# Raw Bass attention block (group norm, softmax attention, residual): ordering of the GpSimd prologue ahead of the reciprocal standard deviation

A Trainium2 kernel in raw Bass, reviewed for correctness before it was run.

## The reference

~~~python
import numpy as np
import jax
import jax.numpy as jnp
def _softmax(x, axis=-1):
    return jax.nn.softmax(x, axis=axis)
def _gelu(x):
    return jax.nn.gelu(x, approximate=True)
def _silu(x):
    return jax.nn.silu(x)
def _sigmoid(x):
    return jax.nn.sigmoid(x)
def _layernorm(x, axis=-1, eps=1e-05):
    m = jnp.mean(x, axis=axis, keepdims=True)
    v = jnp.var(x, axis=axis, keepdims=True)
    return (x - m) / jnp.sqrt(v + eps)
def _scatter_add(tgt, idx, src, axis=0):
    return tgt.at[idx].add(src)
def _segment_sum(src, seg, n):
    return jax.ops.segment_sum(src, seg, n)
kernel_name = 'mk_conv_seq_d1_conv_nhwc128_r2_e515cf'
def setup_inputs(seed: int=0):
    np.random.seed(seed)
    _w = jnp.asarray
    def _rec_inputs():
        import jax
        import jax.numpy as jnp
        _gk = jax.random.key(seed)
        x = -0.0002928 + 1 * jax.random.normal(jax.random.fold_in(_gk, 1), (8, 32, 32, 64), jnp.float32)
        return x
    x = _rec_inputs()
    def _L0_conv_setup():
        import jax, jax.numpy as jnp
        import numpy as np
        GROUPS = 8
        EPS = 1e-05
        def group_norm(x, gamma, beta):
            B, H, W, C = x.shape
            g = GROUPS
            xg = x.reshape(B, H, W, g, C // g)
            mean = jnp.mean(xg, axis=(1, 2, 4), keepdims=True)
            var = jnp.var(xg, axis=(1, 2, 4), keepdims=True)
            xg = (xg - mean) / jnp.sqrt(var + EPS)
            return gamma * xg.reshape(B, H, W, C) + beta
        key = jax.random.key(seed)
        ks = jax.random.split(key, 6)
        B, H, W, C = (8, 32, 32, 64)
        s = 1.0 / np.sqrt(C)
        return {'x': jax.random.normal(ks[0], (B, H, W, C), jnp.float32), 'gamma': jnp.ones((C,), jnp.float32), 'beta': jnp.zeros((C,), jnp.float32), 'wq': jax.random.normal(ks[1], (C, C), jnp.float32) * s, 'bq': jnp.zeros((C,), jnp.float32), 'wk': jax.random.normal(ks[2], (C, C), jnp.float32) * s, 'bk': jnp.zeros((C,), jnp.float32), 'wv': jax.random.normal(ks[3], (C, C), jnp.float32) * s, 'bv': jnp.zeros((C,), jnp.float32), 'wp': jax.random.normal(ks[4], (C, C), jnp.float32) * s, 'bp': jnp.zeros((C,), jnp.float32)}
    _L0_conv_all = _L0_conv_setup()
    _L0_conv_in = {k: v for k, v in _L0_conv_all.items() if k in ('gamma', 'beta', 'wq', 'bq', 'wk', 'bk', 'wv', 'bv', 'wp', 'bp')}
    del _L0_conv_all
    return {'x': x, 'L0_conv_gamma': _L0_conv_in['gamma'], 'L0_conv_beta': _L0_conv_in['beta'], 'L0_conv_wq': _L0_conv_in['wq'], 'L0_conv_bq': _L0_conv_in['bq'], 'L0_conv_wk': _L0_conv_in['wk'], 'L0_conv_bk': _L0_conv_in['bk'], 'L0_conv_wv': _L0_conv_in['wv'], 'L0_conv_bv': _L0_conv_in['bv'], 'L0_conv_wp': _L0_conv_in['wp'], 'L0_conv_bp': _L0_conv_in['bp']}
def reference(x, L0_conv_gamma, L0_conv_beta, L0_conv_wq, L0_conv_bq, L0_conv_wk, L0_conv_bk, L0_conv_wv, L0_conv_bv, L0_conv_wp, L0_conv_bp):
    import jax
    import jax.numpy as jnp
    def _L0_conv_ref(x, gamma, beta, wq, bq, wk, bk, wv, bv, wp, bp):
        import jax, jax.numpy as jnp
        import numpy as np
        GROUPS = 8
        EPS = 1e-05
        def group_norm(x, gamma, beta):
            B, H, W, C = x.shape
            g = GROUPS
            xg = x.reshape(B, H, W, g, C // g)
            mean = jnp.mean(xg, axis=(1, 2, 4), keepdims=True)
            var = jnp.var(xg, axis=(1, 2, 4), keepdims=True)
            xg = (xg - mean) / jnp.sqrt(var + EPS)
            return gamma * xg.reshape(B, H, W, C) + beta
        B, H, W, C = x.shape
        scale = jnp.asarray(C, jnp.float32) ** (-0.5)
        xn = group_norm(x, gamma, beta)
        N = H * W
        xf = xn.reshape(B, N, C)
        q = xf @ wq + bq
        k = xf @ wk + bk
        v = xf @ wv + bv
        attn = jnp.einsum('bnc,bmc->bnm', q, k) * scale
        attn = jax.nn.softmax(attn, axis=-1)
        out = jnp.einsum('bnm,bmc->bnc', attn, v)
        out = out @ wp + bp
        return (xf + out).reshape(B, H, W, C)
    def _gn(v, G=32, eps=1e-05):
        B_, H_, W_, C_ = v.shape
        g = v.reshape(B_, H_, W_, G, C_ // G)
        m = jnp.mean(g, axis=(1, 2, 4), keepdims=True)
        s = jnp.var(g, axis=(1, 2, 4), keepdims=True)
        return ((g - m) / jnp.sqrt(s + eps)).reshape(v.shape)
    def _ln_c(v, eps=1e-06):
        m = jnp.mean(v, axis=-1, keepdims=True)
        s = jnp.var(v, axis=-1, keepdims=True)
        return (v - m) / jnp.sqrt(s + eps)
    def _ln_t(v, eps=1e-05):
        m = jnp.mean(v, axis=-1, keepdims=True)
        s = jnp.var(v, axis=-1, keepdims=True)
        return (v - m) / jnp.sqrt(s + eps)
    def _to_tokens(v):
        B_, H_, W_, C_ = v.shape
        return v.reshape(B_, H_ * W_, C_)
    def _from_tokens(t, like):
        return t.reshape(like.shape)
    x = _L0_conv_ref(x, L0_conv_gamma, L0_conv_beta, L0_conv_wq, L0_conv_bq, L0_conv_wk, L0_conv_bk, L0_conv_wv, L0_conv_bv, L0_conv_wp, L0_conv_bp)
    return x
_drawn_inputs = setup_inputs
def setup_inputs(seed=0):
    import zlib
    import numpy as np
    out = dict(_drawn_inputs(seed))
    spreads = {'L0_conv_gamma': (1.0, 0.2),
     'L0_conv_beta': (0.0, 0.1),
     'L0_conv_bq': (0.0, 0.562),
     'L0_conv_bk': (0.0, 0.8),
     'L0_conv_bv': (0.0, 0.1),
     'L0_conv_bp': (0.0, 0.1)}
    factors = {}
    for name, (base, spread) in spreads.items():
        noise = np.random.default_rng([zlib.crc32(name.encode()), seed]).standard_normal(out[name].shape)
        drawn = base * np.exp(spread * noise) if base else spread * noise
        out[name] = jnp.asarray(drawn.astype(out[name].dtype))
    for name, factor in factors.items():
        out[name] = (out[name] * factor).astype(out[name].dtype)
    return out
~~~

## The kernel before

This version failed with a data race:

~~~text
RaceCondition: Serialization hazard (Pool instruction with Q7 core 0 writing SBUF partitions 64-79 then Pool instruction with Q7 core 4 writing SBUF partitions 64-79): the earlier instruction is Pool instruction #7 and engine Pool is only synchronized with Pool instructions through #5 when the current instruction issues; two Q7 cores both reading, or both writing, the same 16 SBUF partitions at the same time can corrupt data and hang the Pool engine (seen on trn2 hardware). Make the Pool engine wait for the earlier instruction's completion before it issues the current one.
Earlier instruction:
I-184 :  PL Memset out=[dt.float32@keys_guard1_set+65536:[[1024, 1], [1, 1024]]] mode=Const constant=3212836864  update:S[guard_done]++1
Current instruction:
I-186 :  PL TensorTensor wait:S[var_done]>=1 out=[dt.float32@rstd_set:[[1, 128], [1, 1]]] in=[dt.float32@var_eps_set:[[1, 128], [1, 1]], dt.float32@minus_half_set:[[1, 128], [1, 1]]] op=AluOpType.pow  update:S[rstd_done]++1
~~~

~~~python
import numpy as np
import concourse.bass as bass
from concourse import mybir
from contextlib import ExitStack
def attention_block(nc, x, beta, bv, bp, packed_in, out):
    fp32 = mybir.dt.float32
    fp32r = mybir.dt.float32r
    ALU = mybir.AluOpType
    ACT = mybir.ActivationFunctionType
    AX = mybir.AxisListType
    BATCH, HEIGHT, WIDTH, C = x.shape
    PIXELS = HEIGHT * WIDTH
    P = 128
    T = PIXELS // P
    HALF = PIXELS // 2
    PAIRS = T // 2
    SCALE = float(C) ** -0.5
    EPS = 1e-5
    E_RING = 4
    RSTD_AT = 4
    DMA = 16
    MOVES = 6
    x_nat = x.rearrange("b h w c -> b (h w) c").rearrange("b (p t) c -> b p (t c)", p=P)
    out_nat = out.rearrange("b h w c -> b (h w) c").rearrange("b (p t) c -> b p (t c)", p=P)
    def in_all_partitions(v):
        return v.rearrange("(o c) -> o c", o=1).to_broadcast([P, C])
    ctx = ExitStack()
    with ctx:
        def sb(name, shape, dt=fp32):
            return ctx.enter_context(nc.sbuf_tensor(name, shape, dt))
        def ps(name, shape):
            return ctx.enter_context(nc.psum_tensor(name, shape, fp32))
        def sem(name):
            return ctx.enter_context(nc.semaphore(name))
        packed = sb("packed", [P, packed_in.shape[1]])
        identity = packed[:, 0:P]
        group_mean = packed[:, P:2 * P]
        w_qk = packed[:, 2 * P:3 * P]
        w_vp = packed[:, 3 * P:4 * P]
        gamma_col = packed[:, 4 * P:4 * P + 1]
        beta_col = packed[0:C, 4 * P + 1:4 * P + 2]
        bias_qk_in = packed[:, 4 * P + 2:4 * P + 3]
        w_v2 = sb("w_v2", [P, P])
        w_p2 = sb("w_p2", [P, P])
        ones = sb("ones", [P, P])
        beta_wide = sb("beta_wide", [C, P])
        bias_qk = sb("bias_qk", [P, 1])
        bv_all = sb("bv_all", [P, C])
        bp_all = sb("bp_all", [P, C])
        beta_all = sb("beta_all", [P, C])
        bias_v = sb("bias_v", [P, C])
        bias_out = sb("bias_out", [P, C])
        x_in = [sb(f"x_in{u}", [P, T * C]) for u in range(2)]
        x_T = sb("x_T", [P, HALF])
        xn_T = sb("xn_T", [P, HALF])
        bn6 = sb("bn6", [P, 6])
        part_means = bn6[:, 1:6:3]
        part_moments = bn6[:, 2:6:3]
        group_mean_of = sb("group_mean_of", [P, 1])
        mean_diff = sb("mean_diff", [P, 2])
        var_terms = sb("var_terms", [P, 4])
        var_eps = sb("var_eps", [P, 1])
        minus_half = sb("minus_half", [P, 1])
        rstd = sb("rstd", [P, 1])
        gain = sb("gain", [P, 1])
        diag = sb("diag", [C, 2, C])
        residual = sb("residual", [P, BATCH * T * C])
        centred = sb("centred", [P, T * C])
        scaled = sb("scaled", [P, T * C])
        hi = sb("hi", [P, PIXELS], fp32r)
        lo = sb("lo", [P, PIXELS], fp32r)
        queries_hi = [sb(f"queries_hi{u}", [P, PIXELS], fp32r) for u in range(2)]
        queries_lo = [sb(f"queries_lo{u}", [C + 1, PIXELS], fp32r) for u in range(2)]
        keys_hilo = [sb(f"keys_hilo{u}", [P, PIXELS], fp32r) for u in range(2)]
        keys_guard = [sb(f"keys_guard{u}", [C + 1, PIXELS], fp32r) for u in range(2)]
        values = [sb(f"values{u}", [P, T * C]) for u in range(2)]
        chunk_max = sb("chunk_max", [P, T])
        max_T = sb("max_T", [T, P], fp32r)
        probs = [sb(f"probs{k}", [P, PIXELS]) for k in range(E_RING)]
        prob_sum = [sb(f"prob_sum{u}", [P, PIXELS]) for u in range(2)]
        attn_T = sb("attn_T", [P, HALF])
        inv_den = sb("inv_den", [P, T])
        y_mul = sb("y_mul", [P, T * C])
        y_out = [sb(f"y_out{u}", [P, T * C]) for u in range(2)]
        scores = ps("scores", [P, PIXELS])
        wide = [ps(f"wide{k}", [P, PIXELS]) for k in range(2)]
        attn = ps("attn", [P, HALF])
        misc = ps("misc", [P, HALF])
        packed_loaded = sem("packed_loaded")
        rows_loaded = sem("rows_loaded")
        x_loaded = [sem(f"x_loaded{u}") for u in range(2)]
        stacks_moved = sem("stacks_moved")
        max_placed = sem("max_placed")
        y_freed = [sem(f"y_freed{u}") for u in range(2)]
        ones_done = sem("ones_done")
        guard_done = sem("guard_done")
        half_done = sem("half_done")
        zeros_done = sem("zeros_done")
        blocks_done = sem("blocks_done")
        beta_wide_done = sem("beta_wide_done")
        biases_made = sem("biases_made")
        biases_done = sem("biases_done")
        xT_made = sem("xT_made")
        xT_copied = sem("xT_copied")
        bn_done = sem("bn_done")
        moments_done = sem("moments_done")
        mean_made = sem("mean_made")
        mean_done = sem("mean_done")
        diff_done = sem("diff_done")
        diff2_done = sem("diff2_done")
        var_made = sem("var_made")
        var_done = sem("var_done")
        rstd_done = sem("rstd_done")
        gain_done = sem("gain_done")
        xnT_done = sem("xnT_done")
        diag_done = sem("diag_done")
        coef_made = sem("coef_made")
        centred_done = sem("centred_done")
        scaled_done = sem("scaled_done")
        residual_done = sem("residual_done")
        qk_made = sem("qk_made")
        hi_done = sem("hi_done")
        lo_done = sem("lo_done")
        v_made = sem("v_made")
        values_done = sem("values_done")
        wide_made = sem("wide_made")
        max_done = sem("max_done")
        maxT_made = sem("maxT_made")
        maxT_done = sem("maxT_done")
        scores_made = sem("scores_made")
        exp_done = sem("exp_done")
        pv_done = sem("pv_done")
        sum_done = sem("sum_done")
        attnT_done = sem("attnT_done")
        y_made = sem("y_made")
        sum_freed = sem("sum_freed")
        inv_done = sem("inv_done")
        y_mul_done = sem("y_mul_done")
        y_done = sem("y_done")
        def per_channel(ap):
            return ap.unsqueeze(1).to_broadcast([P, T, C])
        def pixels(ap):
            return ap.rearrange("p (t c) -> p t c", t=T)
        FIRST, LOOP_FROM, LOOP_TO = 0, 1, BATCH - 3
        def all_images(eng, prologue, image):
            prologue()
            image(FIRST, FIRST % 2, prior=False, nxt=True, after=True)
            with eng.Fori(LOOP_FROM, LOOP_TO, 2) as b:
                image(b, LOOP_FROM % 2, prior=True, nxt=True, after=True)
                image(b + 1, (LOOP_FROM + 1) % 2, prior=True, nxt=True, after=True)
            image(BATCH - 3, (BATCH - 3) % 2, prior=True, nxt=True, after=True)
            image(BATCH - 2, (BATCH - 2) % 2, prior=True, nxt=True, after=False)
            image(BATCH - 1, (BATCH - 1) % 2, prior=True, nxt=False, after=False)
        block = ctx.enter_context(nc.Block())
        @block.sync
        def _(sp):
            def load_x(b, u):
                sp.dma_start(x_in[u][:, :], x_nat[bass.ds(b, 1)].rearrange("o p f -> (o p) f")).then_inc(x_loaded[u], DMA)
            def stack(p, u):
                sp.wait_ge(hi_done, 2 * p + 2)
                sp.dma_start(queries_hi[u][0:C, :].bitcast(fp32), hi[0:C, :].bitcast(fp32)).then_inc(stacks_moved, DMA)
                sp.dma_start(queries_hi[u][C:P, :].bitcast(fp32), hi[0:C, :].bitcast(fp32)).then_inc(stacks_moved, DMA)
                sp.dma_start(keys_hilo[u][0:C, :].bitcast(fp32), hi[C:P, :].bitcast(fp32)).then_inc(stacks_moved, DMA)
                sp.wait_ge(lo_done, 2 * p + 2)
                sp.dma_start(keys_hilo[u][C:P, :].bitcast(fp32), lo[C:P, :].bitcast(fp32)).then_inc(stacks_moved, DMA)
                sp.dma_start(keys_guard[u][0:C, :].bitcast(fp32), hi[C:P, :].bitcast(fp32)).then_inc(stacks_moved, DMA)
                sp.dma_start(queries_lo[u][0:C, :].bitcast(fp32), lo[0:C, :].bitcast(fp32)).then_inc(stacks_moved, DMA)
            def place_max(p, u):
                sp.wait_ge(maxT_done, p + 1)
                sp.dma_start(queries_lo[u][C:C + 1, :].bitcast(fp32).rearrange("o (t q) -> o t q", t=T),
                             max_T[:, :].bitcast(fp32)).then_inc(max_placed, DMA)
            def store(b, u):
                sp.wait_ge(y_done, b + 1)
                sp.dma_start(out_nat[bass.ds(b, 1)].rearrange("o p f -> (o p) f"), y_out[u][:, :]).then_inc(y_freed[u], DMA)
            def prologue():
                load_x(0, 0)
                sp.dma_start(packed[:, :], packed_in).then_inc(packed_loaded, DMA)
                load_x(1, 1)
                sp.dma_start(bv_all[:, :], in_all_partitions(bv)).then_inc(rows_loaded, DMA)
                sp.dma_start(bp_all[:, :], in_all_partitions(bp)).then_inc(rows_loaded, DMA)
                sp.dma_start(beta_all[:, :], in_all_partitions(beta)).then_inc(rows_loaded, DMA)
                stack(0, 0)
                place_max(0, 0)
            def image(b, u, prior, nxt, after):
                if after:
                    sp.wait_ge(centred_done, b + 1)
                    load_x(b + 2, u)
                if nxt:
                    stack(b + 1, 1 - u)
                if prior:
                    store(b - 1, 1 - u)
                if nxt:
                    place_max(b + 1, 1 - u)
            all_images(sp, prologue, image)
            store(BATCH - 1, (BATCH - 1) % 2)
            for u in range(2):
                sp.wait_ge(y_freed[u], DMA * (BATCH // 2 + 1))
        @block.gpsimd
        def _(pool):
            def rstd_of(s):
                pool.wait_ge(var_done, s + 1)
                if not isinstance(s, int) or s > 0:
                    pool.wait_ge(gain_done, s)
                nc.gpsimd.tensor_tensor(rstd[:, :], var_eps[:, :], minus_half[:, :], ALU.pow).then_inc(rstd_done, 1)
            def prologue():
                nc.gpsimd.memset(minus_half[:, :], -0.5).then_inc(half_done, 1)
                pool.wait_ge(half_done, 1)
                for u in range(2):
                    nc.gpsimd.memset(keys_guard[u][C:C + 1, :].bitcast(fp32), -1.0).then_inc(guard_done, 1)
                rstd_of(0)
                rstd_of(1)
            def image(b, u, prior, nxt, after):
                if not nxt:
                    return
                for i in range(1, T):
                    pool.wait_ge(exp_done, 2 * T * b + 2 * i + 2)
                    if i == 1:
                        pool.wait_ge(sum_freed, b + 1)
                        first = probs[0]
                    else:
                        pool.wait_ge(sum_done, (T - 1) * b + i - 1)
                        first = prob_sum[u]
                    nc.gpsimd.tensor_tensor(prob_sum[u][:, :], first[:, :], probs[i % E_RING][:, :],
                                            ALU.add).then_inc(sum_done, 1)
                    if i == RSTD_AT and after:
                        rstd_of(b + 2)
            all_images(pool, prologue, image)
        @block.scalar
        def _(act):
            def copy_xT(s):
                act.wait_ge(xT_made, s + 1)
                if not isinstance(s, int) or s > 0:
                    act.wait_ge(xnT_done, s)
                nc.scalar.copy(x_T[:, :], misc[:, :]).then_inc(xT_copied, 1)
            def split_hi(p):
                for h in range(2):
                    act.wait_ge(qk_made, 2 * p + h + 1)
                    if h == 0 and (not isinstance(p, int) or p > 0):
                        act.wait_ge(stacks_moved, MOVES * DMA * p)
                    nc.scalar.activation(hi[:, h * HALF:(h + 1) * HALF], wide[0][:, h * HALF:(h + 1) * HALF],
                                         ACT.Identity, bias=bias_qk[:, 0:1]).then_inc(hi_done, 1)
            def copy_attn(b):
                act.wait_ge(pv_done, T * b + T)
                if not isinstance(b, int) or b > 0:
                    act.wait_ge(y_made, b)
                nc.scalar.copy(attn_T[:, :], attn[:, :]).then_inc(attnT_done, 1)
            def prologue():
                copy_xT(0)
                act.wait_ge(biases_done, 3)
                split_hi(0)
                copy_xT(1)
            def image(b, u, prior, nxt, after):
                if nxt:
                    split_hi(b + 1)
                for i in range(T):
                    for h in range(2):
                        act.wait_ge(scores_made, 2 * T * b + 2 * i + h + 1)
                        if i >= E_RING:
                            act.wait_ge(pv_done, T * b + i - E_RING + 1)
                            act.wait_ge(sum_done, (T - 1) * b + max(i - E_RING, 1))
                        elif prior:
                            act.wait_ge(pv_done, T * b + i - E_RING + 1)
                            act.wait_ge(sum_done, (T - 1) * b + i - E_RING + 1)
                        nc.scalar.activation(probs[i % E_RING][:, h * HALF:(h + 1) * HALF],
                                             scores[:, h * HALF:(h + 1) * HALF], ACT.Exp,
                                             scale=SCALE).then_inc(exp_done, 1)
                    if i == 0 and prior:
                        copy_attn(b - 1)
                    if i == 1 and after:
                        copy_xT(b + 2)
            all_images(act, prologue, image)
            copy_attn(BATCH - 1)
        @block.vector
        def _(dve):
            def has_prior(b):
                return not isinstance(b, int) or b > 0
            def part_statistics(s):
                dve.wait_ge(xT_copied, s + 1)
                if has_prior(s):
                    dve.wait_ge(var_made, s)
                nc.vector.bn_stats(bn6[:, :], x_T[:, :]).then_inc(bn_done, 1)
                dve.wait_ge(bn_done, s + 1)
                nc.vector.tensor_scalar(var_terms[:, 2:4], part_moments, 2.0 / HALF, EPS, ALU.mult,
                                        ALU.add).then_inc(moments_done, 1)
            def mean_differences(s):
                dve.wait_ge(mean_made, s + 1)
                nc.vector.reduce_sum(group_mean_of[:, :], misc[:, 0:2], AX.X).then_inc(mean_done, 1)
                dve.wait_ge(mean_done, s + 1)
                nc.vector.tensor_scalar(mean_diff[:, :], part_means, group_mean_of[:, 0:1], None,
                                        ALU.subtract).then_inc(diff_done, 1)
                dve.wait_ge(diff_done, s + 1)
                nc.vector.tensor_tensor(var_terms[:, 0:2], mean_diff[:, :], mean_diff[:, :],
                                        ALU.mult).then_inc(diff2_done, 1)
            def variance(s):
                dve.wait_ge(var_made, s + 1)
                nc.vector.reduce_sum(var_eps[:, :], misc[:, 0:4], AX.X).then_inc(var_done, 1)
            def normalise(s, u):
                dve.wait_ge(rstd_done, s + 1)
                nc.vector.tensor_tensor(gain[:, :], rstd[:, :], gamma_col[:, :], ALU.mult).then_inc(gain_done, 1)
                dve.wait_ge(gain_done, s + 1)
                if has_prior(s):
                    dve.wait_ge(coef_made, s)
                nc.vector.tensor_scalar(diag[:, 0, :], identity[0:C, 0:C], gain[0:C, 0:1], None, ALU.mult)
                nc.vector.tensor_scalar(diag[:, 1, :], identity[0:C, 0:C], group_mean_of[0:C, 0:1], None,
                                        ALU.mult).then_inc(diag_done, 1)
                if has_prior(s):
                    dve.wait_ge(v_made, s)
                nc.vector.tensor_scalar(xn_T[:, :], x_T[:, :], group_mean_of[:, 0:1], gain[:, 0:1],
                                        ALU.subtract, ALU.mult).then_inc(xnT_done, 1)
            def residual_of(s, u):
                dve.wait_ge(coef_made, s + 1)
                nc.vector.tensor_tensor(pixels(centred[:, :]), pixels(x_in[u][:, :]), per_channel(misc[:, C:2 * C]),
                                        ALU.subtract).then_inc(centred_done, 1)
                dve.wait_ge(centred_done, s + 1)
                nc.vector.tensor_tensor(pixels(scaled[:, :]), pixels(centred[:, :]), per_channel(misc[:, 0:C]),
                                        ALU.mult).then_inc(scaled_done, 1)
                dve.wait_ge(scaled_done, s + 1)
                nc.vector.tensor_tensor(pixels(residual[:, bass.ds(s * (T * C), T * C)]), pixels(scaled[:, :]),
                                        per_channel(bias_out[:, :]), ALU.add).then_inc(residual_done, 1)
            def split_lo(p):
                for h in range(2):
                    half = slice(h * HALF, (h + 1) * HALF)
                    dve.wait_ge(hi_done, 2 * p + h + 1)
                    if h == 0 and has_prior(p):
                        dve.wait_ge(stacks_moved, MOVES * DMA * p)
                    nc.vector.scalar_tensor_tensor(lo[:, half], wide[0][:, half], bias_qk[:, 0:1],
                                                   hi[:, half].bitcast(fp32), ALU.add,
                                                   ALU.subtract).then_inc(lo_done, 1)
            def make_values(p, u):
                dve.wait_ge(v_made, p + 1)
                if not (isinstance(p, int) and p < 2):
                    dve.wait_ge(pv_done, T * (p - 1))
                nc.vector.tensor_tensor(pixels(values[u][:, :]), pixels(misc[:, :]), per_channel(bias_v[:, :]),
                                        ALU.add).then_inc(values_done, 1)
            def reduce_chunk(p, j):
                dve.wait_ge(wide_made, T * p + j + 1)
                if j == 0 and has_prior(p):
                    dve.wait_ge(maxT_made, p)
                nc.vector.reduce_max(chunk_max[:, j:j + 1], wide[j % 2][:, :], AX.X).then_inc(max_done, 1)
            def copy_maxT(p):
                dve.wait_ge(maxT_made, p + 1)
                if has_prior(p):
                    dve.wait_ge(max_placed, DMA * p)
                nc.vector.tensor_copy(max_T[:, :], misc[0:T, 0:P]).then_inc(maxT_done, 1)
            def invert(b):
                dve.wait_ge(sum_freed, b + 3)
                nc.vector.reciprocal(inv_den[:, :], misc[:, 0:T]).then_inc(inv_done, 1)
            def finish(b, u):
                dve.wait_ge(inv_done, b + 1)
                dve.wait_ge(y_made, b + 1)
                nc.vector.tensor_tensor(pixels(y_mul[:, :]), pixels(misc[:, :]),
                                        inv_den[:, :].unsqueeze(2).to_broadcast([P, T, C]),
                                        ALU.mult).then_inc(y_mul_done, 1)
                dve.wait_ge(y_mul_done, b + 1)
                dve.wait_ge(y_freed[u], (b - u) * (DMA // 2) + DMA)
                nc.vector.tensor_tensor(y_out[u][:, :], y_mul[:, :], residual[:, bass.ds(b * (T * C), T * C)],
                                        ALU.add).then_inc(y_done, 1)
            def sum_probs(b, u, i):
                dve.wait_ge(exp_done, 2 * T * b + 2 * i + 2)
                if i == 1:
                    dve.wait_ge(sum_freed, b + 1)
                    first = probs[0]
                else:
                    dve.wait_ge(sum_done, (T - 1) * b + i - 1)
                    first = prob_sum[u]
                nc.vector.tensor_tensor(prob_sum[u][:, :], first[:, :], probs[i % E_RING][:, :],
                                        ALU.add).then_inc(sum_done, 1)
            def prologue():
                nc.vector.memset(ones[:, :], 1.0).then_inc(ones_done, 1)
                nc.vector.memset(w_v2[:, :], 0.0).then_inc(zeros_done, 1)
                nc.vector.memset(w_p2[:, :], 0.0).then_inc(zeros_done, 1)
                nc.vector.memset(mean_diff[:, :], 0.0).then_inc(sum_freed, 2)
                for u in range(2):
                    nc.vector.memset(y_out[u][:, 0:1], 0.0).then_inc(y_freed[u], DMA)
                dve.wait_ge(packed_loaded, DMA)
                dve.wait_ge(zeros_done, 2)
                for rows in (slice(0, C), slice(C, P)):
                    nc.vector.tensor_copy(w_v2[rows, rows], w_vp[rows, 0:C]).then_inc(blocks_done, 1)
                    nc.vector.tensor_copy(w_p2[rows, rows], w_vp[rows, C:P]).then_inc(blocks_done, 1)
                nc.vector.tensor_copy(beta_wide[:, :], beta_col.to_broadcast([C, P])).then_inc(beta_wide_done, 1)
                part_statistics(0)
                mean_differences(0)
                variance(0)
                normalise(0, 0)
                dve.wait_ge(biases_made, 1)
                nc.vector.tensor_tensor(bias_qk[:, :], attn[:, 0:1], bias_qk_in, ALU.add).then_inc(biases_done, 1)
                dve.wait_ge(rows_loaded, 3 * DMA)
                nc.vector.tensor_tensor(bias_v[:, :], attn[:, C:2 * C], bv_all[:, :], ALU.add).then_inc(biases_done, 1)
                nc.vector.tensor_tensor(bias_out[:, :], beta_all[:, :], bp_all[:, :], ALU.add).then_inc(biases_done, 1)
                dve.wait_ge(biases_done, 3)
                split_lo(0)
                make_values(0, 0)
                residual_of(0, 0)
                part_statistics(1)
                reduce_chunk(0, 0)
                reduce_chunk(0, 1)
                mean_differences(1)
                reduce_chunk(0, 2)
                reduce_chunk(0, 3)
                variance(1)
                reduce_chunk(0, 4)
                reduce_chunk(0, 5)
                reduce_chunk(0, 6)
                reduce_chunk(0, 7)
                copy_maxT(0)
                normalise(1, 1)
                residual_of(1, 1)
            def image(b, u, prior, nxt, after):
                p, s, v = b + 1, b + 2, 1 - u
                if not nxt:
                    for i in range(1, T):
                        sum_probs(b, u, i)
                        if i == 3:
                            invert(b - 1)
                        if i == 4:
                            finish(b - 1, v)
                    return
                split_lo(p)
                make_values(p, v)
                if after:
                    part_statistics(s)
                reduce_chunk(p, 0)
                reduce_chunk(p, 1)
                if after:
                    mean_differences(s)
                reduce_chunk(p, 2)
                if after:
                    variance(s)
                reduce_chunk(p, 3)
                if prior:
                    invert(b - 1)
                reduce_chunk(p, 4)
                if prior:
                    finish(b - 1, v)
                reduce_chunk(p, 5)
                if after:
                    normalise(s, u)
                reduce_chunk(p, 6)
                reduce_chunk(p, 7)
                copy_maxT(p)
                if after:
                    residual_of(s, u)
            all_images(dve, prologue, image)
            invert(BATCH - 1)
            finish(BATCH - 1, (BATCH - 1) % 2)
        @block.tensor
        def _(pe):
            def has_prior(b):
                return not isinstance(b, int) or b > 0
            def transpose_x(s, u, loads):
                pe.wait_ge(x_loaded[u], loads)
                for tt in range(PAIRS):
                    last = nc.tensor.transpose(misc[:, tt * P:(tt + 1) * P], x_in[u][:, tt * P:(tt + 1) * P],
                                               identity)
                last.then_inc(xT_made, 1)
            def group_means(s):
                pe.wait_ge(bn_done, s + 1)
                nc.tensor.matmul(misc[:, 0:2], group_mean, part_means, start=True,
                                 stop=True).then_inc(mean_made, 1)
            def group_variances(s):
                pe.wait_ge(moments_done, s + 1)
                pe.wait_ge(diff2_done, s + 1)
                nc.tensor.matmul(misc[:, 0:4], group_mean, var_terms[:, :], start=True,
                                 stop=True).then_inc(var_made, 1)
            def coefficients(s):
                pe.wait_ge(diag_done, s + 1)
                nc.tensor.matmul(misc[:, 0:2 * C], ones[0:C, :], diag[:, :, :].rearrange("p a c -> p (a c)"),
                                 start=True, stop=True).then_inc(coef_made, 1)
            def project_qk(p):
                pe.wait_ge(xnT_done, p + 1)
                for tp in range(2):
                    nc.tensor.matmul(wide[0][:, tp * HALF:(tp + 1) * HALF], w_qk[tp * C:(tp + 1) * C, :],
                                     xn_T[tp * C:(tp + 1) * C, :], start=True, stop=True).then_inc(qk_made, 1)
            def project_v(p):
                if has_prior(p):
                    pe.wait_ge(scaled_done, p + 1)
                for tt in range(PAIRS):
                    last = nc.tensor.matmul(misc[:, tt * P:(tt + 1) * P], xn_T[:, tt * P:(tt + 1) * P], w_v2[:, :],
                                            start=True, stop=True)
                last.then_inc(v_made, 1)
            def max_chunk(p, u, j):
                if j == 0:
                    pe.wait_ge(stacks_moved, MOVES * DMA * (p + 1))
                    pe.wait_ge(lo_done, 2 * p + 2)
                elif j > 1:
                    pe.wait_ge(max_done, T * p + j - 1)
                for h in range(2):
                    last = nc.tensor.matmul(wide[j % 2][:, h * HALF:(h + 1) * HALF],
                                            queries_hi[u][:, j * P:(j + 1) * P],
                                            keys_hilo[u][:, h * HALF:(h + 1) * HALF], start=True, stop=True)
                last.then_inc(wide_made, 1)
            def transpose_max(p):
                pe.wait_ge(max_done, T * p + T)
                nc.tensor.matmul(misc[0:T, 0:P], chunk_max[:, :], identity, start=True,
                                 stop=True).then_inc(maxT_made, 1)
            def score_tile(b, u, i):
                if i == 0:
                    pe.wait_ge(max_placed, DMA * (b + 1))
                for h in range(2):
                    half = slice(h * HALF, (h + 1) * HALF)
                    if i > 0:
                        pe.wait_ge(exp_done, 2 * T * b + 2 * i - 1 + h)
                    elif has_prior(b):
                        pe.wait_ge(exp_done, 2 * T * b - 1 + h)
                    nc.tensor.matmul(scores[:, half], keys_hilo[u][:, i * P:(i + 1) * P], queries_hi[u][:, half],
                                     start=True, stop=False)
                    nc.tensor.matmul(scores[:, half], keys_guard[u][:, i * P:(i + 1) * P], queries_lo[u][:, half],
                                     start=False, stop=True).then_inc(scores_made, 1)
            def weigh_values(b, u, i):
                tp, tt = divmod(i, PAIRS)
                v = values[u][:, (2 * tt + tp) * C:(2 * tt + tp + 1) * C]
                pe.wait_ge(exp_done, 2 * T * b + 2 * i + 2)
                if i == 0:
                    pe.wait_ge(values_done, b + 1)
                    if has_prior(b):
                        pe.wait_ge(attnT_done, b)
                nc.tensor.matmul(attn[0:C, :], v, probs[i % E_RING][:, 0:HALF], start=(i == 0), stop=(i == T - 1),
                                 skip_group_check=True)
                nc.tensor.matmul(attn[C:P, :], v, probs[i % E_RING][:, HALF:PIXELS], start=(i == 0),
                                 stop=(i == T - 1), skip_group_check=True).then_inc(pv_done, 1)
            def project_out(b):
                pe.wait_ge(attnT_done, b + 1)
                for tt in range(PAIRS):
                    last = nc.tensor.matmul(misc[:, tt * P:(tt + 1) * P], attn_T[:, tt * P:(tt + 1) * P], w_p2[:, :],
                                            start=True, stop=True)
                last.then_inc(y_made, 1)
            def denominators(b, u):
                pe.wait_ge(sum_done, (T - 1) * (b + 1))
                for j in range(T):
                    tp, tt = divmod(j, PAIRS)
                    t = 2 * tt + tp
                    last = nc.tensor.matmul(misc[:, t:t + 1], prob_sum[u][:, j * P:(j + 1) * P], ones[:, 0:1],
                                            start=True, stop=True)
                last.then_inc(sum_freed, 1)
            def prologue():
                pe.wait_ge(packed_loaded, DMA)
                transpose_x(0, 0, DMA)
                pe.wait_ge(blocks_done, 4)
                pe.wait_ge(beta_wide_done, 1)
                nc.tensor.matmul(attn[:, 0:1], w_qk[0:C, :], beta_col, start=True, stop=True)
                nc.tensor.matmul(attn[:, C:2 * C], beta_wide[:, :], w_v2[0:C, 0:C], start=True,
                                 stop=True).then_inc(biases_made, 1)
                group_means(0)
                group_variances(0)
                pe.wait_ge(var_done, 1)
                project_qk(0)
                project_v(0)
                pe.wait_ge(ones_done, 1)
                pe.wait_ge(values_done, 1)
                coefficients(0)
                pe.wait_ge(scaled_done, 1)
                transpose_x(1, 1, DMA)
                group_means(1)
                max_chunk(0, 0, 0)
                max_chunk(0, 0, 1)
                group_variances(1)
                for j in range(2, T):
                    max_chunk(0, 0, j)
                pe.wait_ge(var_done, 2)
                pe.wait_ge(guard_done, 2)
                transpose_max(0)
                pe.wait_ge(maxT_done, 1)
                coefficients(1)
            def image(b, u, prior, nxt, after):
                p, s, v = b + 1, b + 2, 1 - u
                if nxt:
                    project_qk(p)
                score_tile(b, u, 0)
                if prior:
                    weigh_values(b - 1, v, T - 1)
                if nxt:
                    project_v(p)
                score_tile(b, u, 1)
                weigh_values(b, u, 0)
                if after:
                    pe.wait_ge(values_done, p + 1)
                    transpose_x(s, u, (b - u) * (DMA // 2) + 2 * DMA)
                score_tile(b, u, 2)
                if nxt:
                    max_chunk(p, v, 0)
                weigh_values(b, u, 1)
                if after:
                    group_means(s)
                score_tile(b, u, 3)
                if nxt:
                    max_chunk(p, v, 1)
                weigh_values(b, u, 2)
                if after:
                    group_variances(s)
                if nxt:
                    max_chunk(p, v, 2)
                score_tile(b, u, 4)
                if nxt:
                    max_chunk(p, v, 3)
                weigh_values(b, u, 3)
                if prior:
                    if after:
                        pe.wait_ge(var_done, s + 1)
                    elif nxt:
                        pe.wait_ge(values_done, p + 1)
                    else:
                        pe.wait_ge(maxT_done, b + 1)
                        pe.wait_ge(y_mul_done, b - 1)
                    denominators(b - 1, v)
                score_tile(b, u, 5)
                if nxt:
                    max_chunk(p, v, 4)
                if prior:
                    pe.wait_ge(inv_done, b)
                    project_out(b - 1)
                weigh_values(b, u, 4)
                if nxt:
                    max_chunk(p, v, 5)
                score_tile(b, u, 6)
                if nxt:
                    max_chunk(p, v, 6)
                weigh_values(b, u, 5)
                if nxt:
                    max_chunk(p, v, 7)
                score_tile(b, u, 7)
                if nxt:
                    if prior:
                        pe.wait_ge(y_mul_done, b)
                    else:
                        pe.wait_ge(var_done, s + 1)
                    transpose_max(p)
                weigh_values(b, u, 6)
                if after:
                    pe.wait_ge(maxT_done, p + 1)
                    coefficients(s)
            all_images(pe, prologue, image)
            weigh_values(BATCH - 1, (BATCH - 1) % 2, T - 1)
            pe.wait_ge(y_mul_done, BATCH - 1)
            denominators(BATCH - 1, (BATCH - 1) % 2)
            pe.wait_ge(inv_done, BATCH)
            project_out(BATCH - 1)
_WEIGHTS = ["wq", "wk", "wv", "wp"]
def kernel(**inputs):
    import numpy as _np
    import concourse.bacc as _bacc
    from concourse import mybir as _mybir
    from concourse.bass_utils import run_bass_kernel_spmd as _run
    nc = _bacc.Bacc("TRN2", target_bir_lowering=False, num_devices=1)
    of = {name.removeprefix("L0_conv_"): _np.ascontiguousarray(a) for name, a in inputs.items()}
    channels = of["x"].shape[-1]
    width = channels // 8
    group = (_np.arange(2 * channels) % channels) // width
    identity = _np.eye(2 * channels, dtype=_np.float32)
    group_mean = (group[:, None] == group[None, :]).astype(_np.float32) / _np.float32(4 * width)
    weights = _np.concatenate([of[name] for name in _WEIGHTS], axis=1)
    gamma2, beta2 = (_np.concatenate([of[name], of[name]])[:, None] for name in ("gamma", "beta"))
    bias_qk = _np.concatenate([of["bq"], of["bk"]])[:, None]
    of["packed"] = _np.concatenate([identity, group_mean, _np.concatenate([weights, weights]), gamma2, beta2,
                                    bias_qk], axis=1)
    arrays, args = {}, []
    for name in ("x", "beta", "bv", "bp", "packed"):
        arrays[f"in_{name}_dram"] = of[name]
        args.append(nc.dram_tensor(f"in_{name}_dram", of[name].shape, _mybir.dt.from_np(of[name].dtype),
                                   kind="ExternalInput").ap())
    shape = of["x"].shape
    out = nc.dram_tensor("out_0_dram", shape, _mybir.dt.float32, kind="ExternalOutput").ap()
    attention_block(nc, *args, out)
    r = _run(nc, [arrays], core_ids=[0])
    return r.results[0]["out_0_dram"]
~~~

## The change

The kernel runs group norm, single-head attention and the residual for eight images, with hand-placed semaphores over five engines. GpSimd fills the guard rows of the two key buffers with -1, computes `rstd` as a power of -0.5 and sums the probability tiles. The change makes GpSimd wait for each guard-row memset to complete before it issues its next instruction. That way no Q7 core writes partitions 64-79 while another core still owns a write there.

~~~diff
--- before.py
+++ after.py
@@ -206,8 +206,9 @@
                 nc.gpsimd.memset(minus_half[:, :], -0.5).then_inc(half_done, 1)
                 pool.wait_ge(half_done, 1)
                 for u in range(2):
                     nc.gpsimd.memset(keys_guard[u][C:C + 1, :].bitcast(fp32), -1.0).then_inc(guard_done, 1)
+                    pool.wait_ge(guard_done, u + 1)
                 rstd_of(0)
                 rstd_of(1)
             def image(b, u, prior, nxt, after):
                 if not nxt:
~~~

## The check

The check is the build for the chip, then a run in the instruction-level simulator with its race detector on. The run must end, and the outputs must be finite and agree with the reference within bounds. The ways it can end:

A. it passes
B. a data race: two accesses to the same memory (SBUF, PSUM or DRAM) that nothing orders, a PSUM bank conflict among them
C. a semaphore race: a wait that different increments can meet, or an increment or clear that is not ordered with a wait and can change what the wait sees
D. deadlock or hang: instructions wait on each other for ever, whether the build finds the cycle, the simulator stops, or the run times out
E. NaN or inf turns up in an output or on the way
F. wrong values: finite, but they differ from the reference by more than the check allows
G. a read of memory that was never written or still holds another tile's data, or an access out of bounds
H. the build refuses the kernel: no space, an operand or instruction that the hardware rules do not allow, or a check of the builder such as low-precision accumulation
I. the chip stops the program with an error

## The review, before the run

**The changed lines.** `pool.wait_ge(guard_done, u + 1)` waits for 1 and then 2. Only GpSimd increments `guard_done`, once per memset, so the waits are reachable and unambiguous. The first guard memset is ordered behind the `minus_half` memset by `half_done`. Both guard memsets are complete before `rstd_of(0)`. Every later GpSimd instruction covers 128 partitions, so each Q7 core stays on its own 16 partitions. The reported hazard is closed. PE still sees `guard_done` at 2 before any score tile.

**rstd chain.** `var_eps(s)` is rewritten only after DVE has passed `rstd_done` for s-1. `rstd(s)` is rewritten after `gain_done >= s`. Safe.

**PSUM.** Scores use 2 banks, the wides 4, `attn` 1 and `misc` 1, which is all eight.
- `misc` is shared by many users. Each PE rewrite follows its last reader through `xT_copied` (via `bn_done`), `diff2_done`, `var_done`, `values_done`, `scaled_done`, `inv_done`, `y_mul_done` or `maxT_done`. The special cases b=0, 6 and 7 also hold.
- A score half is rewritten after `exp_done >= 16b+2i-1+h`, which is exactly tile i-1, half h.
- `wide[j%2]` is guarded by `max_done >= 8p+j-1`, and across images by `transpose_max`.
- `attn` is guarded by `attnT_done`.

**DMA buffers.**
- `stacks_moved` is waited on only at multiples of 96, and the next group cannot start before that total.
- `x_loaded`: 16, 32, 48, 64 for each buffer, matching the waits.
- `y_freed`: finish(7) waits for 64 = 16 + 3·16, and the tail waits for 80. Both match.
- `max_T` is rewritten only after `max_placed`.

**DVE on itself.** The dependent reads that follow closely (`bn_done`, `mean_done`, `diff_done`, `gain_done`, `centred_done`, `scaled_done`) carry waits. Distant reuses sit behind later waits on DVE's own work.

**Layout and numerics.** Pixel order n = tp·512+tt·128+p agrees across queries, keys, values, maxima and denominators. The hi/lo split drops only lo·lo. The rounded maximum shifts a whole softmax row, so it cancels. SBUF use is near 110 KiB per partition.

**Deadlock.** The tail is satisfiable: `invert(6)` needs `sum_freed` 9, `denominators(6)` needs `sum_done` 49, and `exp(7,4)` needs 50. The steady loop also orders.

**Least trusted place: `sum_done` at the handover from image 6 to image 7.** GpSimd increments it for images 0..6, seven times each, up to 49. In image 7 DVE takes over through `sum_probs`. Its first call waits only for
`dve.wait_ge(exp_done, 2 * T * b + 2 * i + 2)`, which is 116, and `dve.wait_ge(sum_freed, b + 1)`, which is 8.

The value 116 means exp tile 1 of image 7 is done. That exp waited for `sum_done >= (T - 1) * b + i - E_RING + 1` = 47, which proves only GpSimd's tile 5 of image 6. `sum_freed` 8 comes from `denominators(5)`, which proves only 42. Nothing in `copy_maxT(7)` or the PE stream adds more.

GpSimd's increments 48 and 49 are therefore unordered with DVE's first increment. Several waits can be met by the wrong set:
- GpSimd's tile 7 of image 6 waits for 48.
- ACT's exp tiles 2 and 3 of image 7 wait for 48 and 49.
- `denominators(6)` waits for 49. With 48 GpSimd increments plus one from DVE it could read `prob_sum[0]` before the last add.

Typical timing probably lets GpSimd finish first, because PE's score and value matmuls separate the two events. That does not order the increments. The missing line is a DVE wait for `sum_done >= 49` before its first add. The other semaphores with two producers, `sum_freed` and `y_freed`, have ordered handovers.

The earlier run stopped in the prologue, so its report says nothing about this tail.

Chances: A 0.38, B 0.07, C 0.46, D 0.02, E 0.01, F 0.03, G 0.01, H 0.01, I 0.01.

Forecast: C

## The result

The version failed with a semaphore race.

~~~text
SemaphoreRace: DVE (I-1466) increments semaphore 146:sum_done from 49 to 50 and is not ordered after Pool (I-383)'s wait for it >= 48, which can be met by Pool (I-380) (incremented it to 48) and also by this update: on hardware the wait may pass after either.
~~~

## The repair

A later version passed the same check. Against the failing version:

~~~diff
--- before.py
+++ after.py
@@ -131,6 +131,7 @@
         exp_done = sem("exp_done")
         pv_done = sem("pv_done")
         sum_done = sem("sum_done")
+        last_sum_done = sem("last_sum_done")
         attnT_done = sem("attnT_done")
         y_made = sem("y_made")
         sum_freed = sem("sum_freed")
@@ -258,7 +259,11 @@
                         act.wait_ge(scores_made, 2 * T * b + 2 * i + h + 1)
                         if i >= E_RING:
                             act.wait_ge(pv_done, T * b + i - E_RING + 1)
-                            act.wait_ge(sum_done, (T - 1) * b + max(i - E_RING, 1))
+                            summed = max(i - E_RING, 1)
+                            if nxt:
+                                act.wait_ge(sum_done, (T - 1) * b + summed)
+                            else:
+                                act.wait_ge(last_sum_done, summed)
                         elif prior:
                             act.wait_ge(pv_done, T * b + i - E_RING + 1)
                             act.wait_ge(sum_done, (T - 1) * b + i - E_RING + 1)
@@ -362,10 +367,10 @@
                     dve.wait_ge(sum_freed, b + 1)
                     first = probs[0]
                 else:
-                    dve.wait_ge(sum_done, (T - 1) * b + i - 1)
+                    dve.wait_ge(last_sum_done, i - 1)
                     first = prob_sum[u]
                 nc.vector.tensor_tensor(prob_sum[u][:, :], first[:, :], probs[i % E_RING][:, :],
-                                        ALU.add).then_inc(sum_done, 1)
+                                        ALU.add).then_inc(last_sum_done, 1)
             def prologue():
                 nc.vector.memset(ones[:, :], 1.0).then_inc(ones_done, 1)
                 nc.vector.memset(w_v2[:, :], 0.0).then_inc(zeros_done, 1)
@@ -525,8 +530,11 @@
                     last = nc.tensor.matmul(misc[:, tt * P:(tt + 1) * P], attn_T[:, tt * P:(tt + 1) * P], w_p2[:, :],
                                             start=True, stop=True)
                 last.then_inc(y_made, 1)
-            def denominators(b, u):
-                pe.wait_ge(sum_done, (T - 1) * (b + 1))
+            def denominators(b, u, last_image=False):
+                if last_image:
+                    pe.wait_ge(last_sum_done, T - 1)
+                else:
+                    pe.wait_ge(sum_done, (T - 1) * (b + 1))
                 for j in range(T):
                     tp, tt = divmod(j, PAIRS)
                     t = 2 * tt + tp
@@ -632,7 +640,7 @@
             all_images(pe, prologue, image)
             weigh_values(BATCH - 1, (BATCH - 1) % 2, T - 1)
             pe.wait_ge(y_mul_done, BATCH - 1)
-            denominators(BATCH - 1, (BATCH - 1) % 2)
+            denominators(BATCH - 1, (BATCH - 1) % 2, last_image=True)
             pe.wait_ge(inv_done, BATCH)
             project_out(BATCH - 1)
 _WEIGHTS = ["wq", "wk", "wv", "wp"]
~~~

## Which parts matter

Each of these was run through the same check:

- only the part of the repair at lines 134 to 134 (from `attnT_done = sem("attnT_done")`) of the failing version: failed with a semaphore race, as before
- the repair without its part at lines 261 to 261 (from `act.wait_ge(sum_done, (T - 1) * b + max(i - E_RING, 1))`) of the failing version: deadlocked ("DeadlockException: Deadlock detected! / simulate(): machine quiescent with 14 timeline(s) still parked — deadlock: /   core 0 I-1476: parked on SemWait { wait: SyncWait { sync_type: semaphore, id: 144, ant_name: Some("exp_done"), wait_mode: sem_ge_imm, wait_value: Some(122), wait_reg: None }, receive_overhead_ns: 11 }")
- the repair without its part at lines 365 to 368 (from `dve.wait_ge(sum_done, (T - 1) * b + i - 1)`) of the failing version: failed with a semaphore race, as before
- the repair without its part at lines 635 to 635 (from `denominators(BATCH - 1, (BATCH - 1) % 2)`) of the failing version: deadlocked ("DeadlockException: Deadlock detected! / simulate(): machine quiescent with 38 timeline(s) still parked — deadlock: /   core 0 I-1494: parked on SemWait { wait: SyncWait { sync_type: semaphore, id: 150, ant_name: Some("sum_freed"), wait_mode: sem_ge_imm, wait_value: Some(10), wait_reg: None }, receive_overhead_ns: 7 }")

## Why

**The fault.** `sum_done` has two producers. GpSimd adds seven per image for images 0 to 6 and ends at 49. In image 7 GpSimd returns at `if not nxt:`, and DVE's `sum_probs` goes on incrementing the same semaphore.

Nothing orders DVE's first increment after GpSimd's last ones. For i = 1 in image 7, DVE waits only for:
- `exp_done` 2·8·7 + 2 + 2 = 116, which means tile 1 of image 7 is done;
- `sum_freed` 8, which `denominators(5)` reaches (2 from the memset, then one per image 0 to 5).

The exponentials of tile 1 waited for `sum_done` 7·7 + 1 − 4 + 1 = 47. `denominators(5)` waited for 42. So DVE's first add is known to follow GpSimd's adds only as far as tile 5 of image 6.

GpSimd's add of tile 7 in image 6 waits for 7·6 + 7 − 1 = 48. That is the wait in the message, and the increment to 48 is the add of tile 6. In the simulated run GpSimd was ahead, so DVE's increment went from 49 to 50. The detector judges the ordering, not that timing. With `sum_done` at 47, DVE's increment could make it 48 and open GpSimd's wait.

By the same count, `denominators(6)` and the exponentials of tiles 2 and 3 in image 7 wait for 49, 48 and 49, and could also be met early. The tool reported only GpSimd's wait.

The changed line did not cause this. The tail is identical in the earlier version, whose run stopped in the prologue. The new wait moved the first failure past that hazard.

**The repair.** DVE now increments and waits on `last_sum_done`, counted from 0. Every count on `sum_done` then comes from GpSimd alone. This is a cure: no DVE increment can stand in for a missing GpSimd add. DVE's first add still need not follow GpSimd's last, because it writes `prob_sum[1]` while GpSimd writes `prob_sum[0]`.

The runs of parts separate the roles:
- The declaration alone leaves the race. It is only the name.
- Without the DVE part the race remains, so that part is needed to remove it.
- Without the ACT part the kernel deadlocks. In ACT's order, tile 4 of image 7 follows tiles 0 to 3, which take `exp_done` to 120. Tile 4 waits for `sum_done` 50, and nobody increments past 49. Every wait above 120 then hangs, the reported 122 among them.
- Without the final call's `last_image=True` it deadlocks. PE's last `denominators` waits for `sum_done` 56. DVE's `invert(BATCH - 1)`, after its seven adds, waits for `sum_freed` 10, which only that `denominators` supplies.

The ACT and PE parts therefore keep the moved count reachable. The new branch inside `denominators` was not run separately, but the final call cannot work without it.

**Not settled.** A DVE wait for `sum_done` 49 before its first add would also close the gap by counting. It was not run. The version that passed keeps two producers, ordered by waits, on `sum_freed` and on `y_freed`, but no run shows the detector accepting such a handover of `sum_done`.

## On a chip

The tool says that on hardware the wait may pass after either increment. By the code, if DVE's first add overtook GpSimd's last add of image 6, `denominators(6)` could read `prob_sum[0]` too early, or ACT could overwrite `probs[3]` while GpSimd still reads it, giving wrong values. No chip run is shown, and in the simulated run GpSimd was ahead, so the harm depends on timing.

## The review in hindsight

The review was right, and the deciding step was to ask what DVE's first wait in image 7 actually proves. It followed `dve.wait_ge(exp_done, 2 * T * b + 2 * i + 2)` back to the exponentials' own wait and wrote: "which proves only GpSimd's tile 5 of image 6". It then did the same for `sum_freed` and found 42. From these it concluded that increments 48 and 49 were unordered with DVE's first increment, and it named the wait for 48 that the tool reported.

It also separated likely timing from ordering, which matches the message, where the update went from 49 to 50. Its remark that the earlier report said nothing about the tail is borne out. The line it proposed, a DVE wait for 49, is sound by counting but was not run; the later version used a separate semaphore instead. No real flaw shows.

## What to carry to other kernels

When one engine takes over a cumulative semaphore from another, trace what the new producer's first increment is ordered after, and compare it with every wait still open on lower counts. Favourable timing in the simulator does not settle this. Giving the new producer its own semaphore works only if every waiter on the moved counts moves too; two partial repairs here deadlocked. A run that stops early at one hazard says nothing about the code behind it.
